# A change to a kernel

A Trainium2 kernel in raw Bass. Each change is traced through the code before it is run; then its result is given, and at the end why.

## The inputs

The reference program's inputs, by name, type and shape:

~~~text
x: float32 [4, 256, 128]
cond_1024: float32 [4, 128]
L0_cond_W_mod: float32 [128, 768]
L0_cond_b_mod: float32 [768]
L0_cond_W_qkv: float32 [128, 3072]
L0_cond_W_out: float32 [1024, 128]
L0_cond_b_out: float32 [128]
L0_cond_W1: float32 [128, 512]
L0_cond_b1: float32 [512]
L0_cond_W2: float32 [512, 128]
L0_cond_b2: float32 [128]
L1_cond_w_norm1: float32 [128]
L1_cond_t1_w1: float32 [128, 128]
L1_cond_t1_b1: float32 [128]
L1_cond_t1_w2: float32 [128, 256]
L1_cond_t1_b2: float32 [256]
L1_cond_w_norm2: float32 [128]
L1_cond_t2_w1: float32 [128, 128]
L1_cond_t2_b1: float32 [128]
L1_cond_t2_w2: float32 [128, 256]
L1_cond_t2_b2: float32 [256]
L1_cond_wq: float32 [128, 128]
L1_cond_bq: float32 [128]
L1_cond_wk: float32 [128, 128]
L1_cond_bk: float32 [128]
L1_cond_wv: float32 [128, 128]
L1_cond_bv: float32 [128]
L1_cond_wo: float32 [128, 128]
L1_cond_bo: float32 [128]
L1_cond_w_gate: float32 [128, 512]
L1_cond_w_up: float32 [128, 512]
L1_cond_w_down: float32 [512, 128]
L2_cond_wi: float32 [128, 128]
L2_cond_ni: float32 [128]
L2_cond_wf: float32 [128, 128]
L2_cond_nf: float32 [128]
L2_cond_wg: float32 [128, 128]
L2_cond_ng: float32 [128]
L2_cond_wo: float32 [128, 128]
L2_cond_no_: float32 [128]
L2_cond_gn: float32 [128]
L2_cond_wm1: float32 [1024, 128]
L2_cond_nm1: float32 [128]
L2_cond_wm2: float32 [128, 512]
L2_cond_nm2: float32 [512]
L2_cond_wa0: float32 [128, 128]
L2_cond_na0: float32 [128]
L2_cond_wa1: float32 [1152, 128]
L2_cond_na1: float32 [128]
L2_cond_wa2: float32 [128, 576]
L2_cond_na2: float32 [576]
L2_cond_wa3: float32 [768, 128]
L2_cond_ba3: float32 [768]
L2_cond_na3: float32 [128]
L2_cond_wr: float32 [768]
L2_cond_wa4: float32 [768, 768]
L2_cond_ba4: float32 [768]
L2_cond_na4: float32 [768]
L3_cond_norm_g: float32 [128]
L3_cond_norm_b: float32 [128]
L3_cond_Wq: float32 [128, 128]
L3_cond_bq: float32 [128]
L3_cond_Wk: float32 [128, 128]
L3_cond_bk: float32 [128]
L3_cond_Wv: float32 [128, 128]
L3_cond_bv: float32 [128]
L3_cond_emb_W: float32 [128, 256]
L3_cond_emb_b: float32 [256]
L3_cond_sn_g: float32 [128]
L3_cond_sn_b: float32 [128]
L3_cond_out_W: float32 [128, 128]
L3_cond_out_b: float32 [128]
~~~

## The kernel

This version passes the check below. Parts that the changes do not touch are left out, as marked.

~~~python
import concourse.bass as bass
import numpy as np
from concourse import mybir
from contextlib import ExitStack
F32 = mybir.dt.float32
BF16 = mybir.dt.bfloat16
F32R = mybir.dt.float32r
ALU = mybir.AluOpType
ACT = mybir.ActivationFunctionType
AX = mybir.AxisListType.X
P = 128
NB, SEQ = 4, 256
QT = SEQ // P
TT_ = NB * QT
TOK = NB * SEQ
H = 16
DH0, DH1 = 64, 8
INNER = H * DH0
# ... lines 19 to 23 left out
def columns(sizes):
    at, n = {}, 0
    for name, size in sizes:
        at[name] = (n, n + size)
        n += size
    return at, n
# ... lines 30 to 42 left out
QUANT = [("wa0", P * P), ("wa1", 2 * ADA * P), ("wa2", ADA * P), ("wa3", OUT6 * P), ("wa4", OUT6 * OUT6),
         ("wi", P * P), ("wf", P * P), ("wg", P * P), ("wo", P * P), ("wm1", 2 * FF * P), ("wm2", FF * P)]
QI = {name: n for n, (name, _) in enumerate(QUANT)}
SUMS = [("wa0", 0, P), ("wa1", 0, 768), ("wa1", 768, 2 * ADA), ("wa2", 0, 6 * P), ("wa3", 0, OUT6)]
# ... lines 47 to 53 stand in the diff
        sems = {}
        def S(name):
            if name not in sems:
                sems[name] = ctx.enter_context(nc.semaphore(name))
            return sems[name]
# ... lines 59 to 67 left out
        ident = tabs[:, slice(*TAB["ident"])]
# ... lines 69 to 71 left out
        def part(t, at, name, a=0, b=None):
            s, e = at[name]
# ... lines 74 to 78 left out
        xT = sb("xT", [P, TOK])
        big = sb("big", [P, 4 * TOK])
# ... lines 81 to 90 left out
        def views(area, *named):
            found, n = [], 0
            for shape in named:
                size = int(np.prod(shape))
# ... lines 95 to 103 left out
        nmax = sb("nmax", [P, NB * H // 8, QT, 8])
        rrec = sb("rrec", [P, 2, H])
# ... lines 106 to 110 left out
        qmx = xn[:, 0, :]
        km = sb("km", [P, NB])
        ks = sb("ks", [P, NB])
# ... lines 114 to 125 stand in the diff
        VW = 168
        qk, turned, vz, oT, a4row, a4use = views(area[:, LAYER1_END:], (2, 2 * P), (2 * P,), (TT_, VW), (4, SEQ), (OUT6,), (OUT6,))
        qT, kT, vs, pT = views(area[:, :], (2, 8 * SEQ), (2, 8 * SEQ), (2, QT * INNER), (4, QT * SEQ))
        prob, aT = views(big[:, :], (4, QT * SEQ), (8 * SEQ,))
# ... lines 130 to 133 left out
        par, fT, fTm = views(area[:, :], (NB, OUT6), (TOK,), (TT_, P))
        U_AT = NB * OUT6 + TOK + TT_ * P
# ... lines 136 to 139 left out
        junk, qi, qiT, hq, hqT = views(areab[:, 2 * JUNK_AT:], (2, FF), (3, TT_, P), (3, TOK), (QT, FF), (2, 4, P))
        CTX_AT = JUNK_AT + (2 * FF + 2 * 3 * TOK + QT * FF + 2 * 4 * P) // 2
# ... lines 142 to 151 left out
        junk1, = views(areab[:, 2 * (LAYER1_END + 6 * P + TT_ * VW + 4 * SEQ):], (2, FF))
# ... lines 153 to 158 left out
        bank = [ctx.enter_context(nc.psum_tensor(f"bank{i}", [P, 512], F32)) for i in range(8)]
        bankb = [b[:, :].bitcast(BF16) for b in bank]
        block = ctx.enter_context(nc.Block())
        def row_bc(r, n):
            return r.unsqueeze(1).to_broadcast([r.shape[0], n, r.shape[1]])
# ... lines 164 to 193 left out
        NH = NB * H
        LAG = 14
        STEPS = NH + 22
# ... lines 197 to 199 left out
        PAIRS = NB * H // 2
# ... lines 201 to 222 left out
        def octet(i, offset):
            return at_step(i, offset, 8, NH // 8)
        def quad(i, offset):
# ... lines 226 to 232 stand in the diff
        def shared_uses():
            uses = [("qkv", t) for t in range(QT)] + [("part", n) for n in range(4)]
            for i in range(STEPS):
                uses += [("max", o) for o in octet(i, MAX_TURN)]
                uses += [("qkv", t) for t in of_batch(i, QKV_STEP)]
                uses += [("part", n) for n in of_batch(i, PART_STEP)]
# ... lines 239 to 243 left out
        SHARED_TAKEN = {"qkv": "a1_qkv", "part": "a1_taken", "max": "a1_mTs", "out": "a1_norm", "att": "a1_aT",
# ... lines 245 to 248 left out
            use = SHARED.index((kind, n))
            return (SHARED_TAKEN[SHARED[use - 2][0]], SHARED[use - 2][1] + 1) if use >= 2 else ("xT", 2 * NB + 2)
        def parts_of(i, low, dt):
# ... lines 252 to 257 stand in the diff
               "wr": a4[0][:, 0:OUT6], "wa4": a4[2][:, 0:OUT6]}
        DST = {"wa0": a4[2], "wa1": a4[2], "wa2": a4[2], "wa3": a4[0], "wa4": params}
# ... lines 260 to 267 stand in the diff
            return parts_of(i, 1, F32R)
        def rope_of(i, b):
            return tab_[:, 4 * i + b % 2 * QT:4 * i + b % 2 * QT + QT, :].rearrange("p t (h d) -> p (t h) d", d=DH1)
        @block.sync
# ... lines 272 to 292 left out
        def _(pool):
# ... lines 294 to 297 left out
            pool.tensor_tensor(rstd[:, :], rstd[:, :], halves[:, 0:TT_], ALU.pow).then_inc(S("n0a_rstd"), 1)
            def batch_rstd(b):
                pool.wait_ge(S("a0_variance"), b + 1)
                pool.tensor_tensor(rstd[:, 0:QT], rstd[:, 0:QT], halves[:, 0:QT], ALU.pow).then_inc(S("a0_rstd"), 1)
# ... lines 302 to 307 stand in the diff
                    r = dev2[:, n, 4 * half:4 * half + 4]
                    if tag in STATS:
                        pool.wait_ge(S("stats"), nth(STATS, tag, half))
                        pool.tensor_scalar(r, mv[:, 4 * half:4 * half + 4, 1], eps, None, ALU.add
# ... lines 312 to 320 left out
            def whole_weights(name, lo=0, hi=None):
                j = QI[name]
                r = AC if name == "wa2" else P
                src = wa2s[:, :] if name == "wa2" else part(w2s, W2, name)
                dst = wa2q[:, :] if name == "wa2" else part(w2q, W2, name)
                src, dst = src[:, lo:hi], dst[:, lo:hi]
                pool.tensor_scalar(src, src, wscale[0:r, j:j + 1], MAGIC, ALU.mult, ALU.add).then_inc(S("wq_step"), 1)
                pool.wait_ge(S("wq_step"), steps[0] + 1)
                pool.tensor_scalar(src, src, MAGIC, 1.0, ALU.subtract, ALU.min).then_inc(S("wq_step"), 1)
                pool.wait_ge(S("wq_step"), steps[0] + 2)
                steps[0] += 2
                return pool.tensor_scalar(dst, src, -1.0, None, ALU.max)
# ... lines 333 to 370 left out
        def _(act):
            def acti(o, i, f, **kw):
                return nc.scalar.activation(o, i, f, **kw)
            act.wait_ge(S("col_in"), 16)
            acti(silu_c[:, :], part(cols, COL, "c"), ACT.Silu).then_inc(S("silu_c"), 1)
            def modulated(tag, half, scale, bias, f=ACT.Identity):
                act.wait_ge(S("normed_T"), nth(NORMS, tag, half))
                for b in (2 * half, 2 * half + 1):
                    acti(xT[:, b * SEQ:(b + 1) * SEQ], bank[6 + half][:, (b % 2) * SEQ:(b % 2 + 1) * SEQ],
                         f, scale=scale(b), bias=bias(b)).then_inc(S("xT"), 1)
            def squares(tag, half, src, into):
# ... lines 382 to 384 left out
                for t in half_of(half):
                    m = acti(into[:, half, (t % 4) * P:(t % 4 + 1) * P], src(t), ACT.Square,
# ... lines 387 to 391 left out
            def take_unit(i):
                b, j = i // UNITS, i % UNITS
                act.wait_ge(S("a0_unit"), i + 1)
                src = bank[unit_bank(i)][:, :]
                if j < 4:
                    acti(qT[:, b % 2, 2 * j:2 * j + 2, :], src.rearrange("p (c q) -> p c q", c=2), ACT.Copy,
                         scale=float(DH0) ** -0.5).then_inc(S("a0_qv"), 1)
                elif j >= 8:
                    u = j - 8
                    acti(vs[:, b % 2, u // 2, u % 2 * 512:(u % 2 + 1) * 512], src, ACT.Copy).then_inc(S("a0_qv"), 1)
            def exponents(n):
# ... lines 403 to 405 left out
                for q in range(QT):
                    e = acti(prob[:, n % 4, q, :], bank[n % 4][:, q * SEQ:(q + 1) * SEQ], ACT.Exp,
                             bias=nmax0[:, n % 4, q:q + 1], accum_out=rsum0[:, n % 4, q:q + 1])
                e.then_inc(S("a0_exp"), 1)
            def take_outputs0(p):
                act.wait_ge(S("a0_PV"), p + 1)
                acti(aT[:, p % 8, :], bank[6][:, 0:SEQ], ACT.Copy).then_inc(S("a0_aT"), 1)
            def weight_sum(n):
# ... lines 414 to 421 left out
                acti(absolute[0:r, 0:hi - lo], w, ACT.Abs, accum_out=wsum[0:r, n:n + 1]).then_inc(S("wsum"), 1)
# ... lines 423 to 441 left out
            for i in range(2):
                acti(hid1[:, i, :], bank[3][:, 4 * i:4 * i + 4], ACT.Silu,
# ... lines 444 to 446 left out
            for u in range(8):
                act.wait_ge(S("m0_hmm"), u + 1)
                j, half = u % 4, u // 4
                acti(big[:, j * TOK + half * 512:j * TOK + half * 512 + 512], bank[u][:, :], ACT.Gelu,
# ... lines 451 to 453 left out
            act.wait_ge(S("ada_cols"), 1)
            modulated("n1a", 0, lambda b: ada1[:, 0, b:b + 1], lambda b: ada1[:, 1, b:b + 1])
            act.wait_ge(S("x_ready"), 2)
# ... lines 457 to 470 stand in the diff
                high_parts(m)
            for n in range(4):
                take_part(n)
            act.wait_ge(S("adr_in"), 16)
            acti(SRC["wa0"], SRC["wa0"], ACT.Silu).then_inc(S("silu_row"), 1)
            def ada_square(name):
                n, width = list(ADA_DEVIATIONS).index(name), ADA_DEVIATIONS[name]
                acti(a4[1][:, 0:width], SRC[name], ACT.Square, accum_out=a4s[:, 2:3]).then_inc(S("ada_square"), 1)
            def ada_result(name, s):
# ... lines 480 to 482 left out
                acti(DST[name][:, lo:hi], bank[7][0:NB, 0:hi - lo], ACT.Copy, scale=a4s[:, 5:6]
                     ).then_inc(S("ada_piece"), 1)
            def weave(i):
                if i == WEAVE["wa2"] - 1:
                    act.wait_ge(S("ada_piece"), ada_pieces("wa2"))
                    acti(a4[0][:, 0:ADA], a4[2][:, 0:ADA], ACT.Silu).then_inc(S("silu_row"), 1)
# ... lines 489 to 504 left out
            def exponents1(n):
                act.wait_ge(S("a1_ST"), n + 1)
                if n >= 6:
                    act.wait_ge(S("a1_PV"), (n - 6) // 4 + 1)
                acti(pT1[n % 6], bank[2 + n % 2][:, :], ACT.Exp).then_inc(S("a1_exp"), 1)
            def take_max(o):
                act.wait_ge(S("a1_mT"), o + 1)
                acti(mT[:, o % 2, :], bank[shared_bank("max", o)][:, 0:SEQ], ACT.Copy).then_inc(S("a1_mTs"), 1)
            def take_values(g):
# ... lines 514 to 516 left out
                acti(oT[:, g % 4, :], bank[4][:, 0:SEQ], ACT.Copy).then_inc(S("a1_o"), 1)
            def take_outputs(half):
                act.wait_ge(S("a1_aTmm"), half + 1)
                acti(aT1[half], bank[shared_bank("att", half)][:, :], ACT.Copy).then_inc(S("a1_aT"), 1)
# ... lines 521 to 537 stand in the diff
            def take_par(pieces):
                for k in pieces:
                    act.wait_ge(S("par_mm"), k + 1)
                    acti(par[:, k // 2, k % 2 * 384:(k % 2 + 1) * 384], bank[2 + k % 3][:, 0:384], ACT.Copy
# ... lines 542 to 548 left out
            for u in range(8):
                act.wait_ge(S("m1_mm"), 2 * u + 1)
                j, half = u % 4, u // 4
                acti(big[:, j * TOK + half * 512:j * TOK + half * 512 + 512], bank[m1_bank(2 * u)][:, :],
# ... lines 553 to 555 left out
            def turned(k):
                name, half = WHOLE[k]
                act.wait_ge(S("whole_T"), k + 1)
                acti(qiT[:, PLACE[name], half * 512:half * 512 + 512], bankb[6 + k % 2][:, 0:512],
                     ACT.Copy).then_inc(S("whole_Ts"), 1)
            def product(n, dst, f):
                name, half = WHOLE[n]
                act.wait_ge(S("h2_mm"), n + 1)
                for t in half_of(half):
                    m = acti(dst[:, t, :], two(n)[:, t % 4, :], f, scale=am2[:, half, PLACE[name], t % 4:t % 4 + 1])
# ... lines 566 to 569 left out
            for k in (1, 3, 5):
                name, half = WHOLE[k]
                act.wait_ge(S("l2_scale"), half + 1)
                for t in range(4):
                    o = u3[:, half, PLACE[name], t, :]
                    m = acti(o, o, ACT.Copy, scale=qs[:, half, PLACE[name], t:t + 1])
                m.then_inc(S("h2_scaled"), 1)
            def forgets_T(half):
                act.wait_ge(S("h2_fT"), half + 1)
                acti(fT[:, half * 512:half * 512 + 512], bank[half][:, :], ACT.Copy).then_inc(S("h2_fTs"), 1)
# ... lines 580 to 605 left out
            def hidden_squares(t):
# ... lines 607 to 609 left out
                m = acti(junk[:, t % 2, :], big[:, t * FF:(t + 1) * FF], ACT.Square,
# ... lines 611 to 615 left out
            def hidden_turned(t):
                act.wait_ge(S("m2_hqT"), t + 1)
                acti(hqT[:, t % 2, :, :], bankb[t % 2][:, 0:512], ACT.Copy).then_inc(S("m2_hqTs"), 1)
            act.wait_ge(S("squared"), 2 * len(SQUARED) - 2)
            for t in range(2 * TT_):
                if t < TT_:
                    act.wait_ge(S("m2_mm"), t + 1)
                    acti(big[:, t * FF:(t + 1) * FF], bank[2 * (t % 2) + 2][:, :], ACT.Silu,
# ... lines 624 to 627 left out
                if 0 <= r < TT_ and r % 2 == 0:
                    act.wait_ge(S("l2_scale"), 7 + r // 4)
                    acti(hidn[:, r, :], hidn[:, r, :], ACT.Copy, scale=qs[:, r // 4, 1, r % 4:r % 4 + 1]
# ... lines 631 to 635 left out
            for half in range(2):
                act.wait_ge(S("l3_kmm"), half + 1)
                acti(fT[:, half * 512:half * 512 + 512], bank[half][:, :], ACT.Identity,
                     bias=part(cols, COL, "bk3")).then_inc(S("l3_k"), 1)
            for b in range(NB):
                act.wait_ge(S("l3_kmax"), b // 2 + 1)
                acti(fT[:, b * SEQ:(b + 1) * SEQ], fT[:, b * SEQ:(b + 1) * SEQ], ACT.Exp, bias=km[:, b:b + 1],
                     accum_out=ks[:, b:b + 1]).then_inc(S("l3_kexp"), 1)
            def exp_queries(half):
                act.wait_ge(S("l3_qsub"), half + 1)
                h4 = slice(4 * half, 4 * half + 4)
                acti(ta[:, h4, :], ta[:, h4, :], ACT.Exp).then_inc(S("l3_qexp"), 1)
            exp_queries(0)
            for half in range(2):
                act.wait_ge(S("l3_kT"), half + 1)
                acti(tb[:, 4 * half:4 * half + 4, :], two(half), ACT.Copy).then_inc(S("l3_kt"), 1)
            exp_queries(1)
            for half in range(2):
                act.wait_ge(S("l3_qT"), half + 1)
                acti(xT[:, half * 512:half * 512 + 512], bank[3 + half][:, :], ACT.Copy).then_inc(S("l3_q"), 1)
                act.wait_ge(S("l3_y"), half + 1)
                acti(ta[:, 4 * half:4 * half + 4, :], two(half), ACT.Copy).then_inc(S("l3_ys"), 1)
# ... lines 658 to 660 left out
        def _(pe):
            mm = nc.tensor.matmul
# ... lines 663 to 665 left out
            for j in range(6):
                m = mm(bank[0][:, 4 * j:4 * j + 4], part(w0s, W0, "mod", j * P, (j + 1) * P), silu_c[:, :],
# ... lines 668 to 670 left out
            for b in range(NB):
                for g in range(2):
                    o = (b % 2) * 2 * P + g * P
                    m = mm(bank[1 + b // 2][:, o:o + P], silu_rep[:, b, :],
# ... lines 675 to 685 left out
            def unit(i):
# ... lines 687 to 695 left out
                to, rhs = bank[unit_bank(i)], xT[:, b * SEQ:(b + 1) * SEQ]
                if j < 8:
                    pe.wait_ge(S("wq0_in" if j < 4 else "wk0_in"), 16)
                    for cc in range(2):
                        at = (j // 4) * INNER + (2 * (j % 4) + cc) * P
                        m = mm(to[:, cc * SEQ:(cc + 1) * SEQ], part(w0s, W0, "qkv", at, at + P), rhs,
                               start=True, stop=True)
                else:
                    pe.wait_ge(S("wv0_in"), 16)
                    u = j - 8
                    m = mm(to[:, :], xT[:, b * SEQ + u // 2 * P:b * SEQ + (u // 2 + 1) * P],
# ... lines 707 to 709 left out
            def pair_scores(p):
# ... lines 711 to 715 left out
                for q in range(QT):
                    for a in range(2):
                        r = slice(a * DH0, (a + 1) * DH0)
                        m = mm(bank[(2 * p + a) % 4][:, q * SEQ:(q + 1) * SEQ], qT[r, b % 2, c, q * P:(q + 1) * P],
# ... lines 720 to 722 left out
            def turn0(n):
# ... lines 724 to 728 left out
                for k in range(QT):
                    for q in range(QT):
                        m = nc.tensor.transpose(bank[4 + n % 2][:, k * SEQ + q * P:k * SEQ + (q + 1) * P],
                                                prob[:, n % 4, q, k * P:(k + 1) * P], ident)
                m.then_inc(S("a0_T"), 1)
            def pair_values(p):
# ... lines 735 to 739 left out
                for k in range(QT):
                    for a in range(2):
                        n = 2 * p + a
                        m = mm(bank[6][a * DH0:(a + 1) * DH0, 0:SEQ], vs[:, b % 2, k, (2 * c + a) * DH0:(2 * c + a + 1) * DH0],
                               pT[:, n % 4, k, :], start=(k == 0), stop=(k == QT - 1))
                m.then_inc(S("a0_PV"), 1)
            def result(b):
# ... lines 747 to 752 left out
                for q in range(QT):
                    for c in range(8):
                        m = mm(bank[7][:, q * P:(q + 1) * P], aT[:, c, q * P:(q + 1) * P],
# ... lines 756 to 778 left out
            for n, (name, lo, hi) in enumerate(SUMS):
                j = QI[name]
                m = mm(bank[5][:, j:j + 1], ones[:, :], wsum[:, n:n + 1], start=(lo == 0),
# ... lines 782 to 784 left out
            for i in range(2):
                m = mm(bank[3][:, 4 * i:4 * i + 4], part(w1s, W1, ("t1w1", "t2w1")[i]), part(cols, COL, "c"),
# ... lines 787 to 789 left out
            for i in range(2):
                for half in range(2):
                    m = mm(bank[4][:, 8 * i + 4 * half:8 * i + 4 * half + 4],
# ... lines 793 to 795 left out
            for half in range(2):
                m = mm(bank[4][:, 16 + 4 * half:20 + 4 * half], part(w3s, W3, "emb", half * P, (half + 1) * P),
# ... lines 798 to 802 left out
            def down_half(tag, w, at, name, half, to, ready):
                pe.wait_ge(S(ready[0]), ready[1])
                for t in half_of(half):
                    for j in range(4):
                        m = mm(two(to)[:, t % 4, :], big[:, j * TOK + t * P:j * TOK + (t + 1) * P],
                               part(w, at, name, j * P, (j + 1) * P), start=(j == 0), stop=(j == 3))
                m.then_inc(S(tag), 1)
            for u in range(8):
# ... lines 811 to 814 left out
                m = mm(bank[u][:, :], part(w0s, W0, "w1", j * P, (j + 1) * P), xT[:, half * 512:half * 512 + 512],
# ... lines 816 to 825 left out
            def qkv1(t):
                pe.wait_ge(S("xT"), 2 * NB + t // QT + 1)
                to = to_shared("qkv", t)
# ... lines 829 to 836 stand in the diff
                        m = nc.tensor.transpose(to[:, g * SEQ + t * P:g * SEQ + (t + 1) * P],
# ... lines 838 to 852 stand in the diff
                to = to_shared("max", o)
                for q in range(QT):
# ... lines 855 to 870 stand in the diff
                if g >= 1:
                    pe.wait_ge(S("a1_o"), g)
                for k in range(QT):
                    for n in range(4 * g, 4 * g + 4):
                        at = n % H * (DH1 + 1)
                        m = mm(bank[4][head_rows(n), 0:SEQ], vz[:, n // H * QT + k, at:at + 32],
                               pT1[n % 6][:, k * SEQ:(k + 1) * SEQ], start=(k == 0), stop=(k == QT - 1))
                m.then_inc(S("a1_PV"), 1)
            def turn_values(n):
                b, q = n // QT, n % QT
                pe.wait_ge(S("a1_o"), 4 * b + 4)
                to = to_shared("out", n)
                for g in range(4):
                    m = nc.tensor.transpose(to[:, g * P:(g + 1) * P], oT[:, g, q * P:(q + 1) * P], ident)
                m.then_inc(S("a1_oT"), 1)
            pe.wait_ge(S("msel"), 1)
# ... lines 887 to 900 left out
            def ada_product(name, s):
# ... lines 902 to 907 left out
                for ch in range(n):
                    m = mm(bank[7][0:NB, 0:hi - lo], a4T[0:r, ch, :], ada_weight(name, ch, lo, hi),
# ... lines 910 to 918 left out
            def turn_outputs(half):
                pe.wait_ge(S("a1_norm"), 4 * half + 4)
                to = to_shared("att", half)
                for t in half_of(half):
                    m = nc.tensor.transpose(to[:, (t % 4) * P:(t % 4 + 1) * P], att1[:, t, :], ident)
                m.then_inc(S("a1_aTmm"), 1)
            def outputs(half):
                pe.wait_ge(S("a1_aT"), half + 1)
                to = to_shared("wo", half)
                for t in half_of(half):
                    m = mm(to[:, (t % 4) * P:(t % 4 + 1) * P], aT1[half][:, (t % 4) * P:(t % 4 + 1) * P],
                           part(w1s, W1, "wo"), start=True, stop=True)
                m.then_inc(S("a1_ymm"), 1)
            for i in range(STEPS):
                for o in octet(i, MAX_TURN):
                    turn_max(o)
                if i < NH:
                    scores1(i)
                if 0 <= i - LAG < NH:
                    scores_less_max(i - LAG)
                for t in of_batch(i, QKV_STEP):
                    qkv1(t)
                for n in of_batch(i, PART_STEP):
# ... lines 942 to 951 left out
            def par_products(pieces):
                for k in pieces:
# ... lines 954 to 956 left out
                    mm(bank[2 + k % 3][:, 0:384], part(tabs, TAB, "sel", b * P, (b + 1) * P)[0:NB, :],
# ... lines 958 to 964 left out
            for u in range(16):
# ... lines 966 to 980 left out
                m = mm(bank[m1_bank(u)][:, :], part(w1s, W1, "up" if up else "gate", j * P, (j + 1) * P),
# ... lines 982 to 995 left out
            def whole_product(k, to):
                name, half = WHOLE[k]
                pe.wait_ge(S("whole_Ts"), k + 1)
                for t in half_of(half):
                    m = mm(two(to)[:, t % 4, :], qiT[:, PLACE[name], t * P:(t + 1) * P], part(w2q, W2, name),
# ... lines 1001 to 1003 left out
            def half_T(done, src, half, to):
                for t in half_of(half):
                    m = nc.tensor.transpose(two(to)[:, t % 4, :], src(t), ident)
# ... lines 1007 to 1027 left out
            def hidden_product(t):
# ... lines 1029 to 1032 left out
                for s in range(2):
                    m = mm(bank[2 * (t % 2) + 2 + s][:, :], qiT[:, 0, t * P:(t + 1) * P],
# ... lines 1035 to 1040 left out
            for t in range(TT_ + 1):
# ... lines 1042 to 1049 left out
                if t >= 1:
                    r = t - 1
                    pe.wait_ge(S("m2_hqTs"), r + 1)
                    for c in range(4):
                        m = mm(two(6 + r // 4)[:, r % 4, :], hqT[:, r % 2, c, :], part(w2q, W2, "wm2", c * P, (c + 1) * P),
# ... lines 1055 to 1059 left out
            for half in range(2):
                pe.wait_ge(S("xT"), 4 * NB + 2 * half + 2)
                mm(bank[half][:, :], part(w3s, W3, "qkv", 2 * P, 3 * P), xT[:, half * 512:half * 512 + 512],
                   start=True, stop=True).then_inc(S("l3_kmm"), 1)
            for t in range(TT_):
                mm(bank[2 + t // 2][:, (t % 2) * 2 * P:(t % 2 + 1) * 2 * P], xT[:, t * P:(t + 1) * P],
# ... lines 1066 to 1069 left out
            def contexts(half):
                pe.wait_ge(S("l3_kt"), half + 1)
                pe.wait_ge(S("l3_v"), half + 1)
                for b in (2 * half, 2 * half + 1):
                    for k in range(QT):
                        m = mm(two(2 + 3 * half)[:, b, :], tb[:, b * QT + k, :], big[:, (b * QT + k) * P:(b * QT + k + 1) * P],
# ... lines 1076 to 1098 left out
        def _(dve):
# ... lines 1100 to 1164 left out
            def worths(tag, half, at, n, weight, step):
                wait_dev(tag, half)
                after(step)
                r = dev2[:, dev_index(tag), 4 * half:4 * half + 4].unsqueeze(1).to_broadcast([P, n, 4])
                a, q = am2[:, half, at:at + n, :], qs[:, half, at:at + n, :]
                link(tt(a, top2[:, half, at:at + n, :], r))
# ... lines 1171 to 1173 left out
                V.scalar_tensor_tensor(a, a, 1.0 / 127.0, wclip[:, QI[weight]:QI[weight] + n].unsqueeze(2)
                                       .to_broadcast([P, n, 4]), ALU.mult, ALU.mult).then_inc(S("l2_scale"), 1)
# ... lines 1176 to 1181 left out
            def residual(half, src, at, j, ready, n):
                dve.wait_ge(S(ready), n)
                for t in half_of(half):
                    m = V.scalar_tensor_tensor(ta[:, t, :], src[:, t % 4, :], am2[:, half, at, t % 4:t % 4 + 1],
                                               par_of(t, j), ALU.mult, ALU.mult)
                after(mark(m))
                h4 = slice(4 * half, 4 * half + 4)
# ... lines 1189 to 1191 left out
            V.tensor_copy(silu_rep[:, :, :], silu_c[:, :].unsqueeze(2).to_broadcast([P, NB, P])).then_inc(S("silu_rep"), 1)
# ... lines 1193 to 1208 left out
            link(tt(mod0[:, :, :], bank[0][:, 0:24].rearrange("p (j b) -> p j b", b=NB),
                    part(cols, COL, "b_mod").unsqueeze(2).to_broadcast([P, 6, NB]), ALU.add))
# ... lines 1211 to 1233 left out
            def worth0(p):
                dve.wait_ge(S("a0_exp"), 2 * p + 2)
                at = 2 * p % 4
                V.reciprocal(rrec0[:, at:at + 2, :], rsum0[:, at:at + 2, :]).then_inc(S("a0_rec"), 1)
# ... lines 1238 to 1291 left out
            link(tt(wclip[:, :], bank[5][:, 0:len(QUANT)], part(tabs, TAB, "inv_n")))
# ... lines 1293 to 1295 left out
            link(tt(ada1[:, 0:2, :], bank[4][:, 0:8].rearrange("p (j b) -> p j b", b=NB),
                    part(cols, COL, "t1b2").unsqueeze(2).to_broadcast([P, 2, NB]), ALU.add))
            link(tt(ada1[:, 2:4, :], bank[4][:, 8:16].rearrange("p (j b) -> p j b", b=NB),
                    part(cols, COL, "t2b2").unsqueeze(2).to_broadcast([P, 2, NB]), ALU.add))
            for i, w in ((0, "wn1"), (2, "wn2")):
                link(ts(ada1[:, i, :], ada1[:, i, :], 1.0, part(cols, COL, w), ALU.add, ALU.mult))
            link(tt(emb3[:, :, :], bank[4][:, 16:24].rearrange("p (j b) -> p j b", b=NB),
                    part(cols, COL, "embb").unsqueeze(2).to_broadcast([P, 2, NB]), ALU.add))
# ... lines 1304 to 1307 left out
            def mlp_out(half):
                dve.wait_ge(S("m0_ymm"), half + 1)
                h4 = slice(4 * half, 4 * half + 4)
# ... lines 1311 to 1318 left out
            def table(t, name, lo, hi):
                return part(tabs, TAB, name, t % QT * 2 * DH1, (t % QT + 1) * 2 * DH1)\
                    .rearrange("p (i d) -> p i d", i=2)[:, :, lo:hi].unsqueeze(2).to_broadcast([P, 2, H, hi - lo])
# ... lines 1322 to 1325 left out
            def take_qkv(t):
                dve.wait_ge(S("a1_qkvmm"), t + 1)
                src = bank[shared_bank("qkv", t)]
                tt(vz[:, t, 0:H * (DH1 + 1)].rearrange("p (h c) -> p h c", c=DH1 + 1)[:, :, 0:DH1],
                   src[:, 2 * P:3 * P].rearrange("p (h d) -> p h d", d=DH1),
                   part(rows, ROW, "bqkv1", 2 * P, 3 * P).rearrange("p (h d) -> p h d", d=DH1), ALU.add)
                tt(qk[:, t % 2, :], src[:, 0:2 * P], part(rows, ROW, "bqkv1", 0, 2 * P),
                   ALU.add).then_inc(S("a1_qkv"), 1)
            def rope(t):
                dve.wait_ge(S("a1_qkv"), t + 1)
                if t >= 4:
                    dve.wait_ge(S("a1_lo"), 2 * (t // QT - 1))
                tt(roped(t), heads(qk[:, t % 2, :], 0, 8), table(t, "cos", 0, 8))
                if t >= 1:
                    dve.wait_ge(S("a1_rope"), t)
                tt(heads(turned, 0, 4), heads(qk[:, t % 2, :], 4, 8), table(t, "sin", 0, 4))
# ... lines 1342 to 1348 stand in the diff
            def top1(n):
                dve.wait_ge(S("a1_S"), n + 1)
                V.tensor_reduce(nmax[:, n // 8, :, n % 8], bank[n % 2][:, :].rearrange("p (q k) -> p q k", q=QT), AX,
                                ALU.max, negate=True).then_inc(S("a1_max"), 1)
            def max_parts(o):
# ... lines 1354 to 1357 left out
                src = nmax[:, o, :, :].unsqueeze(2).to_broadcast([P, QT, 8, 8])
                link(V.tensor_copy(both[:, :, :, :, 0], src))
                tt(both[:, :, :, :, 1], src, both[:, :, :, :, 0].bitcast(F32), ALU.subtract).then_inc(S("a1_nm"), 1)
            def normalise1(n):
# ... lines 1362 to 1366 left out
                tt(att1[:, n, :].rearrange("p (h d) -> p h d", d=DH1), o[:, :, 0:DH1],
                   rrec[:, n % 2, :].unsqueeze(2).to_broadcast([P, H, DH1])).then_inc(S("a1_norm"), 1)
            dve.wait_ge(S("vz_ones"), 1)
            V.tensor_copy(msel[:, :], part(tabs, TAB, "msel")).then_inc(S("msel"), 1)
# ... lines 1371 to 1428 left out
            def attention_out(half):
                dve.wait_ge(S("a1_ymm"), half + 1)
                h4 = slice(4 * half, 4 * half + 4)
# ... lines 1432 to 1435 left out
            for i in range(STEPS):
                for o in octet(i, MAX_PARTS):
                    max_parts(o)
                if i < NH:
                    top1(i)
                for t in of_batch(i - 1, QKV_STEP):
                    take_qkv(t)
                for t in of_batch(i - 1, ROPE_STEP):
                    rope(t)
                for m in of_batch(i, LOW_STEP):
# ... lines 1446 to 1456 left out
            def gated_hidden(u):
# ... lines 1458 to 1460 left out
                o = big[:, j * TOK + half * 512:j * TOK + half * 512 + 512]
                tt(o, o, bank[m1_bank(2 * u + 1)][:, :]).then_inc(S("m1_u"), 1)
            def mlp_out1(half):
                dve.wait_ge(S("m1_ymm"), half + 1)
                h4 = slice(4 * half, 4 * half + 4)
# ... lines 1466 to 1493 left out
            def gated(half):
                dve.wait_ge(S("h2_act"), 5 + half)
                h4 = slice(4 * half, 4 * half + 4)
                return mark(tt(fTm[:, h4, :], fTm[:, h4, :], row_bc(part(rows, ROW, "gn"), 4)))
            for half in range(2):
                dve.wait_ge(S("h2_act"), 3 + half)
                h4 = slice(4 * half, 4 * half + 4)
# ... lines 1501 to 1504 left out
                for b in (2 * half, 2 * half + 1):
                    V.tensor_tensor_scan(xT[:, b * SEQ:(b + 1) * SEQ], fT[:, b * SEQ:(b + 1) * SEQ],
                                         bank[2 + half][:, (b % 2) * SEQ:(b % 2 + 1) * SEQ], 0.0,
# ... lines 1508 to 1580 left out
            for half in range(2):
                h4, b2 = slice(4 * half, 4 * half + 4), slice(2 * half, 2 * half + 2)
                m = tt(batched(xs[:, h4, :]), batched(xs[:, h4, :]),
                       fTm[:, b2, :].unsqueeze(2).to_broadcast([P, 2, QT, P]), ALU.add)
# ... lines 1585 to 1591 left out
            def heads_of(half):
                return slice(half * 4 * H, (half + 1) * 4 * H)
            def by_head(v):
                return v.unsqueeze(2).to_broadcast([P, 4 * H, DH1])
            for half in range(2):
                hs = heads_of(half)
                for t in half_of(half):
                    dve.wait_ge(S("l3_qv"), t // 2 * 2 + 2)
                    src = bank[2 + t // 2][:, (t % 2) * 2 * P:(t % 2 + 1) * 2 * P]
                    tt(big[:, t * P:(t + 1) * P], src[:, P:2 * P], part(rows, ROW, "bqv3", P, 2 * P), ALU.add)
                    m = tt(ta[:, t, :], src[:, 0:P], part(rows, ROW, "bqv3", 0, P), ALU.add)
# ... lines 1603 to 1624 left out
            for half in range(2):
                dve.wait_ge(S("l3_omm"), half + 1)
                h4 = slice(4 * half, 4 * half + 4)
                link(tt(batched(ta[:, h4, :]), batched(two(half)),
                        cond[:, 2 * half:2 * half + 2, :].unsqueeze(2).to_broadcast([P, 2, QT, P])))
                tt(ta[:, h4, :], ta[:, h4, :], xs[:, h4, :], ALU.add).then_inc(S("result"), 1)
def shape_tables():
    at, n = columns(TABLES)
    t = np.zeros((P, n), np.float32)
    pos = np.arange(SEQ, dtype=np.float32)
    inv = (1.0 / (np.float32(10000.0) ** (np.arange(0, DH1, 2, dtype=np.float32) / np.float32(DH1)))).astype(np.float32)
    ang = (pos[:, None] * inv[None, :]).astype(np.float32)
    ang = np.concatenate([ang, ang], axis=1)
    cos, sin = np.cos(ang), np.sin(ang)
    sin[:, :DH1 // 2] *= -1.0
    scale = np.float32(DH1) ** np.float32(-0.5)
    for name, v in (("cos", cos), ("sin", sin)):
        both = np.stack([v * scale, v], axis=1)
        both = both.reshape(QT, P, 2 * DH1).transpose(1, 0, 2).reshape(P, -1)
        t[:, slice(*at[name])] = both
# ... lines 1645 to 1655 stand in the diff
    return t
def chunks(w):
    return w.reshape(-1, P, w.shape[1]).transpose(1, 0, 2).reshape(P, -1)
def kernel(**inputs):
    import concourse.bacc as _bacc
    from concourse.bass_utils import run_bass_kernel_spmd as _run
    a = {k: np.asarray(v) for k, v in inputs.items()}
# ... lines 1663 to 1665 left out
    w0 = np.concatenate([L(0, "W_mod"), L(0, "W_qkv"), chunks(L(0, "W_out")), L(0, "W1"), chunks(L(0, "W2"))], 1)
    w1 = np.concatenate([L(1, "t1_w1"), L(1, "t1_w2"), L(1, "t2_w1"), L(1, "t2_w2"), L(1, "wq"), L(1, "wk"),
                         L(1, "wv"), L(1, "wo"), L(1, "w_gate"), L(1, "w_up"), chunks(L(1, "w_down"))], 1)
    w2 = np.concatenate([L(2, "wa0").T, L(2, "wa1").T, L(2, "wa3").T, chunks(L(2, "wa4").T), L(2, "wi").T,
                         L(2, "wf").T, L(2, "wg").T, L(2, "wo").T, L(2, "wm1").T, chunks(L(2, "wm2").T)], 1)
    wa2 = L(2, "wa2").T.reshape(6, AC, P).transpose(1, 0, 2).reshape(AC, -1)
    w3 = np.concatenate([L(3, "Wq"), L(3, "Wv"), L(3, "Wk"), L(3, "out_W"), L(3, "emb_W")], 1)
    def col(v):
        return v.reshape(-1, P).T
    cols = np.concatenate([c.T, col(L(0, "b_mod")), col(L(0, "b1")), col(L(1, "t1_b1")), col(L(1, "t1_b2")),
# ... lines 1676 to 1679 left out
    rows = np.concatenate([bm[2 * P:3 * P], bm[5 * P:], L(0, "b_out"), L(0, "b2"), L(1, "bq"), L(1, "bk"),
                           L(1, "bv"), L(1, "bo"), L(2, "ni"), L(2, "nf"), L(2, "ng"), L(2, "no_"), L(2, "gn"),
                           L(2, "nm1"), L(2, "nm2"), L(3, "bq"), L(3, "bv"), L(3, "out_b"), c.reshape(-1)])
    shared = np.concatenate([L(2, n) for n in ("na0", "na1", "na2", "na3", "ba3", "wr", "na4", "ba4")])
    adr = np.concatenate([c, np.broadcast_to(shared, (NB, shared.size))], 1)
    arrays = {"x": a["x"].reshape(TOK, P), "w0": w0, "w1": w1, "w2": w2, "wa2": wa2, "w3": w3, "col": cols,
              "row": rows[None, :], "adr": adr, "tab": shape_tables()}
    arrays = {k: np.ascontiguousarray(v) for k, v in arrays.items()}
    nc = _bacc.Bacc("TRN2", target_bir_lowering=False, num_devices=1)
    args = [nc.dram_tensor(n, v.shape, F32, kind="ExternalInput").ap() for n, v in arrays.items()]
    out = nc.dram_tensor("out", (TOK, P), F32, kind="ExternalOutput").ap()
    cond_seq_kernel(nc, *args, out)
    r = _run(nc, [arrays], core_ids=[0])
    return r.results[0]["out"].reshape(NB, SEQ, P)
~~~

## The check

Each version is built for the chip and then run in the instruction-level simulator with its race detector on. The run must end, and the outputs must be finite and agree with the reference within bounds. A version can fail by a data race, a semaphore race, a deadlock, NaN or inf, wrong values, a read of memory that it has not written, or a refusal by the build. The simulator fills memory that was never written with NaN and refuses most reads of bytes that still belong to an earlier tile.

## Change 1, to the kernel above

~~~diff
--- before.py
+++ after.py
@@ -47,7 +47,7 @@
 SUMS += [("wa4", i * OUT6, (i + 1) * OUT6) for i in range(6)]
 SUMS += [("wi", 0, P), ("wf", 0, P), ("wg", 0, P), ("wo", 0, P), ("wm1", 0, 2 * FF), ("wm2", 0, FF)]
 TABLES = [("cos", QT * 2 * DH1), ("sin", QT * 2 * DH1), ("ident", P), ("blocks", P),
-          ("sel", NB * P), ("inv_n", 11), ("msel", 2 * P)]
+          ("sel", NB * P), ("inv_n", 11), ("msel", 8)]
 def cond_seq_kernel(nc, x, w0, w1, w2, wa2, w3, col, row, adr, tab, out):
     ctx = ExitStack()
     with ctx:
@@ -114,12 +114,13 @@
         def placed(name, shape, dt=F32):
             return ctx_area.enter_context(nc.sbuf_tensor(name, shape, dt))
         with ExitStack() as ctx_area:
-            qaT = placed("qaT", [P, 4, TOK], F32R)
-            kaT = placed("kaT", [P, 4, TOK], F32R)
+            qaT = placed("qaT", [P, 4, 2 * SEQ], F32R)
+            kaT = placed("kaT", [P, 4, 2 * SEQ], F32R)
+            kaM = placed("kaM", [P, H, SEQ], F32R)
             mT = placed("mT", [P, 2, SEQ], F32R)
             nmx = placed("nmx", [P, QT, P], F32R)
-            msel = placed("msel", [P, 2 * P], F32R)
-        LAYER1_END = 8 * TOK + 2 * SEQ + QT * P + 2 * P
+            msel = placed("msel", [P, 8], F32R)
+        LAYER1_END = 16 * SEQ + H * SEQ + 2 * SEQ + QT * P + 8
         AREA = H * SEQ + 8 * SEQ + QT * INNER + 3 * QT * SEQ + 2 * QT * SEQ + QT * INNER + 8 * SEQ
         area = sb("area", [P, AREA])
         areab = area[:, :].bitcast(BF16)
@@ -226,7 +227,7 @@
             return at_step(i, offset, 4, NH // 4)
         def out_tile(i, offset):
             return [2 * b + q for q in range(QT) for b in at_step(i, offset + q, H, NB)]
-        QKV_STEP, ROPE_STEP, HIGH_STEP, LOW_STEP, PART_STEP = (1, 3), (2, 4), (7, 8), (8, 9), (9, 10, 11, 12)
+        QKV_STEP, ROPE_STEP, HIGH_STEP, LOW_STEP, PART_STEP = (1, 3), (2, 4), (7, 8), (8, 9), (9, 10, 13, 14)
         def of_batch(i, steps):
             b, j = i // H + 1, i % H
             return [len(steps) * b + n for n, at in enumerate(steps) if at == j and b < NB]
@@ -252,6 +253,9 @@
             t = qka[:, i].rearrange("p t (h r d) -> p (t h) r d", r=4, d=DH1)
             t = t[:, :, low::2, :] if i == 0 else t[:, :, 2 * low:2 * low + 2, :]
             return t.bitcast(dt) if dt is not F32 else t
+        def masked_key(n):
+            r = head_rows(n)
+            return kaM[r, n % H, :], kaT[r, n % H // 4, n // H % 2 * SEQ:(n // H % 2 + 1) * SEQ]
         def head_rows(n):
             return slice(32 * (n % 4), 32 * (n % 4) + 32)
         SRC = {"wa0": part(adrs, ADR, "c"), "wa1": a4[2][:, 0:P], "wa2": a4[0][:, 0:ADA], "wa3": a4[2][:, 0:P],
@@ -260,8 +264,8 @@
         def m1_bank(u):
             return u if u < 8 else (u - 6) % 8
         def part_place(n):
-            b, i, c = n // 4, n // 2 % 2, n % 2
-            return (qaT, kaT)[i][:, 2 * c:2 * c + 2, b * SEQ:(b + 1) * SEQ]
+            b, i, c = n // 4, 1 - n // 2 % 2, n % 2
+            return (qaT, kaT)[i][:, 2 * c:2 * c + 2, b % 2 * SEQ:(b % 2 + 1) * SEQ]
         def hi_of(i, dt=F32R):
             return parts_of(i, 0, dt)
         def lo_of(i):
@@ -302,6 +306,7 @@
             for b in range(NB):
                 batch_rstd(b)
             pool.memset(vz[:, :, :], 1.0).then_inc(S("vz_ones"), 1)
+            pool.memset(kaM[:, :, :].bitcast(F32), 0.0).then_inc(S("kaM_zero"), 1)
             def deviation(tag, which=(0, 1)):
                 n, (eps, width) = dev_index(tag), DEVIATIONS[tag]
                 for half in which:
@@ -457,14 +462,24 @@
             squares("n1a", 1, lambda t: xs[:, t, :], junk1)
             modulated("n1a", 1, lambda b: ada1[:, 0, b:b + 1], lambda b: ada1[:, 1, b:b + 1])
             def high_parts(m):
-                b, i = m // 2, m % 2
+                b, i = m // 2, 1 - m % 2
                 act.wait_ge(S("a1_rope"), QT * (b + 1))
                 if b >= 1:
-                    act.wait_ge(S("a1_part"), 4 * (b - 1) + 2 * (i + 1))
+                    act.wait_ge(S("a1_part"), 4 * (b - 1) + 2 * (m % 2 + 1))
                 acti(hi_of(i), rope_of(i, b).unsqueeze(2).to_broadcast([P, QT * H, 2, DH1]), ACT.Copy
                      ).then_inc(S("a1_hi"), 1)
+            def mask_key(n):
+                if n < 4:
+                    act.wait_ge(S("kaM_zero"), 1)
+                if n >= H:
+                    act.wait_ge(S("a1_ST"), n - H + 1)
+                act.wait_ge(S("a1_taken"), 4 * (n // H) + 4)
+                dst, src = masked_key(n)
+                acti(dst, src, ACT.Copy).then_inc(S("a1_kM"), 1)
             def take_part(n):
                 act.wait_ge(S("a1_part"), n + 1)
+                if n >= 8:
+                    act.wait_ge(S("a1_kM" if n % 4 < 2 else "a1_ST"), H * (n // 4 - 1))
                 acti(part_place(n), bank[shared_bank("part", n)][:, :].rearrange("p (g t) -> p g t", g=2), ACT.Copy
                      ).then_inc(S("a1_taken"), 1)
             for m in range(2):
@@ -521,17 +536,23 @@
             def norm1b(half):
                 act.wait_ge(S("x_ready"), 3 + half)
                 squares("n1b", half, lambda t: xs[:, t, :], junk1)
+            for i in range(4):
+                mask_key(i)
             for i in range(STEPS):
                 for o in octet(i, MAX_TAKE):
                     take_max(o)
                 if 0 <= i - LAG < NH:
                     exponents1(i - LAG)
+                if i + 4 < H:
+                    mask_key(i + 4)
                 for g in quad(i, VALUES_TAKE):
                     take_values(g)
                 for m in of_batch(i, HIGH_STEP):
                     high_parts(m)
                 for n in of_batch(i - 1, PART_STEP):
                     take_part(n)
+                if H <= i + 1 < NH:
+                    mask_key(i + 1)
                 if i == ATT_TAKE:
                     take_outputs(0)
                 weave(i)
@@ -829,8 +850,8 @@
                 mm(to[:, 0:3 * P], xT[:, t * P:(t + 1) * P], part(w1s, W1, "qkv"), start=True, stop=True
                    ).then_inc(S("a1_qkvmm"), 1)
             def turn_part(n):
-                b, i, c = n // 4, n // 2 % 2, n % 2
-                pe.wait_ge(S("a1_lo"), 2 * b + i + 1)
+                b, i, c = n // 4, 1 - n // 2 % 2, n % 2
+                pe.wait_ge(S("a1_lo"), 2 * b + n // 2 % 2 + 1)
                 to = to_shared("part", n)
                 for g in range(2):
                     for t in range(QT):
@@ -838,15 +859,15 @@
                                                 qka[:, i, t, (2 * c + g) * P:(2 * c + g + 1) * P], ident)
                 m.then_inc(S("a1_part"), 1)
             def scores1(n):
-                b, g, r = n // H, n % H // 4, head_rows(n)
-                pe.wait_ge(S("a1_taken"), 4 * b + 4)
+                g, at = n % H // 4, n // H % 2 * SEQ
+                pe.wait_ge(S("a1_kM"), n + 1)
                 if n < 2:
                     pe.wait_ge(S("x_ready"), 2)
                 else:
                     pe.wait_ge(S("a1_max"), n - 1)
                 for q in range(QT):
-                    m = mm(bank[n % 2][:, q * SEQ:(q + 1) * SEQ], qaT[r, g, b * SEQ + q * P:b * SEQ + (q + 1) * P],
-                           kaT[r, g, b * SEQ:(b + 1) * SEQ], start=True, stop=True)
+                    m = mm(bank[n % 2][:, q * SEQ:(q + 1) * SEQ], qaT[:, g, at + q * P:at + (q + 1) * P],
+                           kaM[:, n % H, :], start=True, stop=True)
                 m.then_inc(S("a1_S"), 1)
             def turn_max(o):
                 pe.wait_ge(S("a1_nm"), o + 1)
@@ -855,16 +876,15 @@
                     m = nc.tensor.transpose(to[:, q * P:(q + 1) * P], nmx[:, q, :].bitcast(F32), ident)
                 m.then_inc(S("a1_mT"), 1)
             def scores_less_max(n):
-                b, g, r = n // H, n % H // 4, head_rows(n)
+                g, at = n % H // 4, n // H % 2 * SEQ
                 pe.wait_ge(S("a1_mTs"), n // 8 + 1)
                 if n >= 2:
                     pe.wait_ge(S("a1_exp"), n - 1)
                 for k in range(QT):
                     to = bank[2 + n % 2][:, k * SEQ:(k + 1) * SEQ]
-                    mm(to, kaT[r, g, b * SEQ + k * P:b * SEQ + (k + 1) * P], qaT[r, g, b * SEQ:(b + 1) * SEQ],
-                       start=True, stop=False)
-                    m = mm(to, msel[r, g % 2 * P:(g % 2 + 1) * P],
-                           mT[r, n // 8 % 2, :], start=False, stop=True)
+                    mm(to, kaM[:, n % H, k * P:(k + 1) * P], qaT[:, g, at:at + SEQ], start=True, stop=False)
+                    m = mm(to, msel[:, n % 8:n % 8 + 1].to_broadcast([P, P]), mT[:, n // 8 % 2, :],
+                           start=False, stop=True)
                 m.then_inc(S("a1_ST"), 1)
             def values1(g):
                 pe.wait_ge(S("a1_exp"), 4 * g + 4)
@@ -1342,7 +1362,7 @@
                 link(tt(heads(turned, 4, 8), heads(qk[:, t % 2, :], 0, 4), table(t, "sin", 4, 8)))
                 tt(roped(t), roped(t), heads(turned, 0, 8), ALU.add).then_inc(S("a1_rope"), 1)
             def low_parts(m):
-                b, i = m // 2, m % 2
+                b, i = m // 2, 1 - m % 2
                 dve.wait_ge(S("a1_hi"), m + 1)
                 tt(lo_of(i), rope_of(i, b).unsqueeze(2).to_broadcast([P, QT * H, 2, DH1]), hi_of(i, F32), ALU.subtract
                    ).then_inc(S("a1_lo"), 1)
@@ -1645,11 +1665,10 @@
     p = np.arange(P)
     t[:, slice(*at["ident"])] = np.eye(P)
     t[:, slice(*at["blocks"])] = (p[:, None] // DH1 == p[None, :] // DH1)
-    msel = np.zeros((P, 2, P), np.float32)
+    msel = np.zeros((P, 8), np.float32)
     for h in range(8):
-        at_row = 32 * (h % 4) + 2 * h
-        msel[at_row:at_row + 2, h // 4, :] = 1.0
-    t[:, slice(*at["msel"])] = msel.reshape(P, 2 * P)
+        msel[2 * h:2 * h + 2, h] = 1.0
+    t[:, slice(*at["msel"])] = msel
     t[:, slice(*at["inv_n"])] = np.array([1.0 / size for _, size in QUANT], np.float32)
     for b in range(NB):
         t[b, at["sel"][0] + b * P:at["sel"][0] + (b + 1) * P] = 1.0
~~~

### Trace

1. Hunks in order.
- `TABLES`: msel goes from 2P=256 columns to 8.
- Placed tensors: qaT and kaT shrink to [P,4,512]; new kaM [P,16,256] F32R; msel [P,8]; new `LAYER1_END`.
- `PART_STEP` becomes (9,10,13,14).
- New `masked_key`; `part_place` is key first, with batch parity.
- Pool: kaM memset, semaphore kaM_zero.
- ACT: `high_parts` order, new `mask_key` with a1_kM, waits in `take_part`, calls in the loop.
- PE: `turn_part`, `scores1` and `scores_less_max` over all 128 rows.
- DVE: `low_parts` order.
- Host: msel table.

2. Space and aliasing. In words, 2048 + 2048 + 4096 + 512 + 256 + 8 = 8968. The formula gives 16*256 + 16*256 + 512 + 256 + 8 = 8968, so they agree. The old value was 9216, and AREA is 14848. New offsets: kaM 4096..8192, mT 8192, nmx 8704, msel 8960, qk 8968, turned 9480, vz 9736..11080, oT to 12104, a4row to 12872, a4use to 13640. All fit. Each start is a multiple of 32 bytes (8968*4 = 35872 = 32*1121). `junk1` starts at 12104, on a4row as before.

3. Does the kaM memset hit live layer-0 data? kT holds 4096..8192. The memset follows `batch_rstd(3)`, which waits `a0_variance` 4. Batch 3's result consumes aT, which needs every PV, and those need every score read of kT. Pool is therefore behind all kT readers. vz, now at 9736, lies in vs, whose last readers are the same PV matmuls. Whether a scratch in the omitted lines also lies in 4096..8192 cannot be seen.

4. Does PE see the zero rows? `mask_key(0..3)` waits kaM_zero 1, and ACT's increment of a1_kM follows. `scores1(n)` waits `S("a1_kM"), n + 1`, so Pool to ACT to PE is a chain. Later masks come after it on ACT. Slot n%H always receives quadrant n%4 (16 is a multiple of 4), so the other 96 rows stay zero across batches.

5. Are the scores right? For n=5: g=1, rows 32..63, kaT[r,1,0:256] into kaM[r,5]. PE multiplies qaT[:,1] by kaM[:,5]; rows outside 32..63 give finite times 0. All 128 rows of qaT are filled by 128-row part copies, so no NaN enters. n=21: slot 5, columns 256..511, batch 1; matches.

6. Swapped parts. m=0 gives i=1 (keys) in both `high_parts` and `low_parts`. `turn_part` n=0,1 has i=1 and waits a1_lo 1; n=2,3 has i=0 and waits a1_lo 2. `part_place` n=0,1 is kaT, n=2,3 qaT. For m=2, `high_parts` waits a1_part 2, the two key turns of batch 0; for m=3 it waits 4. The rope slots wait for both lows of batch b-2. Consistent.

7. Maxima. `both` receives `[P, QT, 8, 8]` with a last index of 2: 8*8*2 = 128 columns, column 16*rep + 2*h + {0,1}. The old rows 32*(h%4)+2h were rep 2*(h%4). The new rows 2h, 2h+1 are rep 0. The view's definition is omitted, but the old table and the shapes both support this layout. Selector column n%8 picks exactly the two parts of head n%8, once. mT is written on all rows by `take_max`, so zero selectors meet finite data.

8. Coverage of `mask_key`: 0..3 before the loop, i+4 for i=0..11 gives 4..15, and i+1 for i=15..62 gives 16..63. Each occurs once and in order, so a1_kM counts match.

9. Does `mask_key` deadlock? At ACT i=15: `take_part(7)` (PE step 14) precedes `mask_key(16)`, which needs a1_taken 8 and a1_ST 1. Earlier in that iteration `exponents1(1)` required ST 2. PE step 16 needs kM 17, produced at ACT i=15. Middle, n=40 at ACT i=39: ST 25 is needed, while `exponents1(25)` already needed 26. Last, n=63 at i=62: ST 48 against 49 already met. No cycle.

10. Reuse of kaT and qaT. `take_part(8)` at ACT i=26 waits kM 16, long since issued. `take_part(10)` at i=30 waits ST 16; PE issues `scores_less_max(15)` at step 29, before `turn_part(10)`. Those scores need kM 30 (ACT i=28) and exp 14 (ACT i=27). For b=3, kM 32 and ST 32 (PE step 45, take at i=46). ST 16 also covers `scores1` reads, since the skill page on TensorE states matmuls complete in program order. Batch 1 uses the untouched slot 1.

11. kaM overwrite: `mask_key(n)` waits ST n-15, the increment of `scores_less_max(n-16)`, the last reader of that slot. That read also follows `scores1(n-16)`. Closed.

12. Shared banks with parts at 13 and 14. `shared_uses` reads `PART_STEP`, so the list and the PE loop move together. Could `turn_max` at step s wait on a part turned at s-1, whose take sits behind `exponents1(s-14)`? That needs another use between the two. Had an octet turned at 14, its use-2 would be part 5 (taken at ACT i=11), unless an out tile lands at 13. A batch's out tiles need its last exponent at 16b+29, so they fall near steps 1 to 3 modulo 16. The exact offsets are omitted; the printed ones show no cycle.

13. Race view. ACT reads of kaT after its own writes wait a1_taken 4b+4. PE's dropped wait on a1_taken is carried by that wait followed by a1_kM. The mT slot reuse at octet o comes after ACT has seen ST well past 8(o-1). Par's area 0..3072 is written after par_mm, behind all PE score reads.

14. Operands. ACT copies of 32 partitions start at 0/32/64/96. GpSimd memset targets SBUF. PE stationary `msel[:, n%8:n%8+1].to_broadcast([P, P])` has step 0 in a free dimension with partitions still in dim 0, which is the encoding's step/count form. Each group's first matmul has start=True, the second False, over the same 256 columns and 128 rows. The Trainium skill does not say whether a zero-step F32R stationary operand or an F32 memset under F32R meets a builder rule, so some refusal risk remains.

15. Weighing: no printed line gives a fault. The riskiest new access is ACT's rewrite of kaM for the next batch while PE may still read it; `act.wait_ge(S("a1_ST"), n - H + 1)` closes it. What remains open is builder acceptance and hidden scratch placement. The version is expected to pass.

Verdict before the run: it passes the check (chance of passing: 77 in 100).

### Result

The version passed the check. It also gave the right result on a Trainium2 chip.

## Why change 1 passed

A near version failed with a data race:

~~~text
RaceCondition: Single-core race (core 0)
READ(qaT) without proper synchronization with prior op WRITE(qaT) which is Activation instruction #312, but this READ is only synchronized with Activation instructions through #311.
Prior Instruction I-955 : ACT Activation wait:S[a1_ST]>=4 out=[dt.float32r@qaT_set+1024:[[2048, 128], [512, 2], [1, 256]]] in=[dt.float32@bank6_set:[[512, 128], [1, 512]], 0, 1, 0] func=ActivationFunctionType.Copy  update:S[a1_taken]++1
[cut]
~~~

From that version to this one (the hunks that bear on the fault; 3 others are left out):

~~~diff
--- before.py
+++ after.py
@@ -228,5 +228,5 @@
         def out_tile(i, offset):
             return [2 * b + q for q in range(QT) for b in at_step(i, offset + q, H, NB)]
-        QKV_STEP, ROPE_STEP, HIGH_STEP, LOW_STEP, PART_STEP = (1, 3), (2, 4), (7, 8), (8, 9), (9, 10, 11, 12)
+        QKV_STEP, ROPE_STEP, HIGH_STEP, LOW_STEP, PART_STEP = (1, 3), (2, 4), (7, 8), (8, 9), (9, 10, 13, 14)
         def of_batch(i, steps):
             b, j = i // H + 1, i % H
@@ -265,5 +265,5 @@
             return u if u < 8 else (u - 6) % 8
         def part_place(n):
-            b, i, c = n // 4, n // 2 % 2, n % 2
+            b, i, c = n // 4, 1 - n // 2 % 2, n % 2
             return (qaT, kaT)[i][:, 2 * c:2 * c + 2, b % 2 * SEQ:(b % 2 + 1) * SEQ]
         def hi_of(i, dt=F32R):
@@ -480,5 +480,5 @@
                 act.wait_ge(S("a1_part"), n + 1)
                 if n >= 8:
-                    act.wait_ge(S("a1_ST"), 4 * (n - 4) - 16)
+                    act.wait_ge(S("a1_kM" if n % 4 < 2 else "a1_ST"), H * (n // 4 - 1))
                 acti(part_place(n), bank[shared_bank("part", n)][:, :].rearrange("p (g t) -> p g t", g=2), ACT.Copy
                      ).then_inc(S("a1_taken"), 1)
@@ -546,6 +546,4 @@
                 if i + 4 < H:
                     mask_key(i + 4)
-                if H <= i + 1 < NH:
-                    mask_key(i + 1)
                 for g in quad(i, VALUES_TAKE):
                     take_values(g)
@@ -554,4 +552,6 @@
                 for n in of_batch(i - 1, PART_STEP):
                     take_part(n)
+                if H <= i + 1 < NH:
+                    mask_key(i + 1)
                 if i == ATT_TAKE:
                     take_outputs(0)
~~~

The riskiest reuse is the two-slot `qaT`: batch 2's parts overwrite batch 0's columns. The last PE reader there is `scores_less_max(15)`, at PE step 29.

In the near version `take_part(9)` ran at ACT i=27. It wrote `qaT` groups 2 and 3 after `act.wait_ge(S("a1_ST"), 4 * (n - 4) - 16)`, which is 4. `exponents1(13)` had by then proved 14 heads done, so heads 14 and 15 could still read group 3. The message fits: offset 1024 is group 2, and the wait is `S[a1_ST]>=4`. The reader is likely `scores_less_max(14)`, step 28. PE had just waited a1_kM 29, whose `mask_key(28)` stood directly before that take on ACT, which explains #311 against #312.

The passing code sends n=8,9 to `kaT`, which only ACT's own mask copies read; they wait a1_kM 16. Query parts 10 and 11 move to ACT i=30 and 31 and wait a1_ST 16, `H * (n // 4 - 1)`. PE can reach that count: `mask_key(29)` runs at i=28 and `exponents1(13)` at i=27. `mask_key(32)` now follows `take_part(11)` within i=31, so its wait for a1_taken 12 can be met.

The deciding rule comes from the code and the message: an overwrite must wait for the slot's last reader.

The trace in hindsight. The forecast was right. Step 10 decided it: take at i=30, a1_ST 16, last reader `scores_less_max(15)` at step 29, with kM 30 and exp 14 available. The near run failed on exactly this slot. Step 9 added the order of `take_part` before `mask_key`, though its worked trip was i=15, not i=31.



Steps 3 and 13 rested partly on left-out lines (scratch placement, the wait before par's products), step 7 on the unseen view of `both`, and step 12 on a guess at the out-tile offsets. The result settles the doubts of step 14: the builder accepted the zero-step `msel` operand and the F32 memset under F32R, and the chip gave the right result.

To carry over. When a per-batch buffer is cut to two slots, find the last reader of the old batch, lagged passes included, and check that each overwrite waits for that reader's count or for one that covers it. Then check that the writer's queue has already issued everything that count needs.
